# Number of PSUM banks in the attention phase's slot ring made a parameter and set to seven

A Trainium2 kernel in raw Bass, reviewed for correctness before it was run.

## The reference

~~~python
import numpy as np
import jax
import jax.numpy as jnp
def _softmax(x, axis=-1):
    return jax.nn.softmax(x, axis=axis)
def _gelu(x):
    return jax.nn.gelu(x, approximate=True)
def _silu(x):
    return jax.nn.silu(x)
def _sigmoid(x):
    return jax.nn.sigmoid(x)
def _layernorm(x, axis=-1, eps=1e-05):
    m = jnp.mean(x, axis=axis, keepdims=True)
    v = jnp.var(x, axis=axis, keepdims=True)
    return (x - m) / jnp.sqrt(v + eps)
def _scatter_add(tgt, idx, src, axis=0):
    return tgt.at[idx].add(src)
def _segment_sum(src, seg, n):
    return jax.ops.segment_sum(src, seg, n)
kernel_name = 'mk_decoder_postln_d1_seqx_r8_4d1f5e'
def setup_inputs(seed: int=0):
    np.random.seed(seed)
    _w = jnp.asarray
    def _rec_inputs():
        import jax
        import jax.numpy as jnp
        _rk = jax.random.key(seed)
        x = 7.22e-05 + 1 * jax.random.normal(jax.random.fold_in(_rk, 1), (32, 128, 128), jnp.float32)
        _lenS = 128 - jax.random.randint(jax.random.fold_in(_rk, 7), (32,), 0, max(1, 128 // 4) + 1, jnp.int32)
        _lenS2 = 128 - jax.random.randint(jax.random.fold_in(_rk, 8), (32,), 0, max(1, 128 // 4) + 1, jnp.int32)
        _ctx_1024P = jax.random.normal(jax.random.fold_in(_rk, 11), (32, 16, 128), jnp.float32)
        _ctx_1024c = jax.random.dirichlet(jax.random.fold_in(_rk, 511), 0.3 * jnp.ones((16,), jnp.float32), (32, 128))
        _ctx_1024t = jnp.einsum('bsk,bkd->bsd', _ctx_1024c, _ctx_1024P)
        _ctx_1024t = _ctx_1024t * jax.lax.rsqrt(jnp.mean(jnp.square(_ctx_1024t)) + 1e-12) * 0.953939
        ctx_1024 = 4.13588e-05 + 0.999923 * (_ctx_1024t + 0.3 * jax.random.normal(jax.random.fold_in(_rk, 611), (32, 128, 128), jnp.float32))
        _validS = jnp.arange(128)[None, :] < _lenS[:, None]
        _validS2 = jnp.arange(128)[None, :] < _lenS2[:, None]
        _causal = jnp.tril(jnp.ones((128, 128), dtype=bool))
        mask_BxS2_bf1 = jnp.ones((32, 128), dtype=bool)
        mask_BxS2_bk0 = jnp.logical_not(jnp.broadcast_to(_validS2[:, :], (32, 128)))
        return (x, ctx_1024, mask_BxS2_bf1, mask_BxS2_bk0)
    x, ctx_1024, mask_BxS2_bf1, mask_BxS2_bk0 = _rec_inputs()
    def _L0_attn_setup():
        import jax, jax.numpy as jnp
        import numpy as np
        from math import sqrt
        ROPE_BASE = 6000.0
        def _rope_tables(seq_len, rope_dim, dtype):
            inv_freq = 1.0 / ROPE_BASE ** (jnp.arange(0, rope_dim, 2, dtype=jnp.float32) / rope_dim)
            t = jnp.arange(seq_len, dtype=jnp.float32)
            freqs = jnp.outer(t, inv_freq)
            emb = jnp.concatenate([freqs, freqs], axis=-1)
            return (jnp.cos(emb).astype(dtype), jnp.sin(emb).astype(dtype))
        def _rotate_half(x):
            x1, x2 = jnp.split(x, 2, axis=-1)
            return jnp.concatenate([-x2, x1], axis=-1)
        key = jax.random.key(seed)
        k1, k2, k3 = jax.random.split(key, 3)
        B, S, D = (2, 256, 128)
        H, DK = (16, 64)
        x = jax.random.normal(k1, (B, S, D), dtype=jnp.float32)
        W_qkv = jax.random.normal(k2, (3, H, DK, D), dtype=jnp.float32) * 0.02
        W_o = jax.random.normal(k3, (D, H * DK), dtype=jnp.float32) * 0.02
        return {'x': x, 'W_qkv': W_qkv, 'W_o': W_o}
    _L0_attn_all = _L0_attn_setup()
    _L0_attn_in = {k: v for k, v in _L0_attn_all.items() if k in ('W_qkv', 'W_o')}
    del _L0_attn_all
    def _L0_xattn_setup():
        import jax, jax.numpy as jnp
        import numpy as np
        D_MODEL = 128
        N_HEADS = 16
        NUM_KV_HEADS = 4
        D_K = D_MODEL // N_HEADS
        ROPE_BASE = 10000.0
        def _apply_rope(x, dim, base=ROPE_BASE, position_offset=0):
            T = x.shape[2]
            dtype = x.dtype
            theta = base ** (-jnp.arange(0, dim, 2, dtype=dtype) / dim)
            positions = jnp.arange(position_offset, position_offset + T, dtype=dtype)[:, None]
            angles = positions * theta[None, :]
            sin = jnp.sin(angles)[None, None]
            cos = jnp.cos(angles)[None, None]
            x1 = x[..., :dim // 2]
            x2 = x[..., dim // 2:dim]
            return jnp.concatenate([x1 * cos - x2 * sin, x1 * sin + x2 * cos], axis=-1)
        key = jax.random.key(seed)
        ks = jax.random.split(key, 7)
        B, Tq, Tkv = (4, 256, 256)
        s = 1.0 / np.sqrt(D_MODEL)
        return {'query': jax.random.normal(ks[0], (B, Tq, D_MODEL), jnp.float32), 'key_value': jax.random.normal(ks[1], (B, Tkv, D_MODEL), jnp.float32), 'query_mask': jnp.ones((B, Tq), dtype=bool), 'kv_mask': jax.random.randint(ks[2], (B, Tkv), 0, 2) > 0, 'w_q': jax.random.normal(ks[3], (D_MODEL, D_MODEL), jnp.float32) * s, 'w_k': jax.random.normal(ks[4], (D_MODEL, NUM_KV_HEADS * D_K), jnp.float32) * s, 'w_v': jax.random.normal(ks[5], (D_MODEL, NUM_KV_HEADS * D_K), jnp.float32) * s, 'w_out': jax.random.normal(ks[6], (D_MODEL, D_MODEL), jnp.float32) * s}
    _L0_xattn_all = _L0_xattn_setup()
    _L0_xattn_in = {k: v for k, v in _L0_xattn_all.items() if k in ('w_q', 'w_k', 'w_v', 'w_out')}
    del _L0_xattn_all
    def _L0_ffn_setup():
        import jax, jax.numpy as jnp
        import numpy as np
        B, T, D, E, FF, K = (4, 128, 128, 8, 256, 2)
        SINKHORN_ITERS = 3
        def _sinkhorn(log_alpha, iters=SINKHORN_ITERS):
            for _ in range(iters):
                log_alpha = log_alpha - jax.nn.logsumexp(log_alpha, axis=-1, keepdims=True)
                log_alpha = log_alpha - jax.nn.logsumexp(log_alpha, axis=-2, keepdims=True)
            gates = jnp.exp(log_alpha)
            return gates / (jnp.sum(gates, axis=-1, keepdims=True) + 1e-08)
        key = jax.random.key(seed)
        ks = jax.random.split(key, 7)
        scale = 0.02
        return {'x': jax.random.normal(ks[0], (B, T, D), dtype=jnp.float32), 'router_w': jax.random.normal(ks[1], (E, D), dtype=jnp.float32) * scale, 'router_b': jnp.zeros((E,), dtype=jnp.float32), 'temperature': jnp.ones((1,), dtype=jnp.float32) * 0.5, 'wg': jax.random.normal(ks[2], (E, D, FF), dtype=jnp.float32) * scale, 'wp': jax.random.normal(ks[3], (E, D, FF), dtype=jnp.float32) * scale, 'wo': jax.random.normal(ks[4], (E, FF, D), dtype=jnp.float32) * scale}
    _L0_ffn_all = _L0_ffn_setup()
    _L0_ffn_in = {k: v for k, v in _L0_ffn_all.items() if k in ('router_w', 'router_b', 'temperature', 'wg', 'wp', 'wo')}
    del _L0_ffn_all
    return {'x': x, 'ctx_1024': ctx_1024, 'mask_BxS2_bf1': mask_BxS2_bf1, 'mask_BxS2_bk0': mask_BxS2_bk0, 'L0_attn_W_qkv': _L0_attn_in['W_qkv'], 'L0_attn_W_o': _L0_attn_in['W_o'], 'L0_xattn_w_q': _L0_xattn_in['w_q'], 'L0_xattn_w_k': _L0_xattn_in['w_k'], 'L0_xattn_w_v': _L0_xattn_in['w_v'], 'L0_xattn_w_out': _L0_xattn_in['w_out'], 'L0_ffn_router_w': _L0_ffn_in['router_w'], 'L0_ffn_router_b': _L0_ffn_in['router_b'], 'L0_ffn_temperature': _L0_ffn_in['temperature'], 'L0_ffn_wg': _L0_ffn_in['wg'], 'L0_ffn_wp': _L0_ffn_in['wp'], 'L0_ffn_wo': _L0_ffn_in['wo']}
def reference(x, ctx_1024, mask_BxS2_bf1, mask_BxS2_bk0, L0_attn_W_qkv, L0_attn_W_o, L0_xattn_w_q, L0_xattn_w_k, L0_xattn_w_v, L0_xattn_w_out, L0_ffn_router_w, L0_ffn_router_b, L0_ffn_temperature, L0_ffn_wg, L0_ffn_wp, L0_ffn_wo):
    import jax
    import jax.numpy as jnp
    def _L0_attn_ref(x, W_qkv, W_o):
        import jax, jax.numpy as jnp
        import numpy as np
        from math import sqrt
        ROPE_BASE = 6000.0
        def _rope_tables(seq_len, rope_dim, dtype):
            inv_freq = 1.0 / ROPE_BASE ** (jnp.arange(0, rope_dim, 2, dtype=jnp.float32) / rope_dim)
            t = jnp.arange(seq_len, dtype=jnp.float32)
            freqs = jnp.outer(t, inv_freq)
            emb = jnp.concatenate([freqs, freqs], axis=-1)
            return (jnp.cos(emb).astype(dtype), jnp.sin(emb).astype(dtype))
        def _rotate_half(x):
            x1, x2 = jnp.split(x, 2, axis=-1)
            return jnp.concatenate([-x2, x1], axis=-1)
        B, S, D = x.shape
        _, H, DK, _ = W_qkv.shape
        rope_dim = DK // 2
        qkv = jnp.einsum('bsm,qhdm->bqhsd', x, W_qkv)
        cos, sin = _rope_tables(S, rope_dim, x.dtype)
        qk = qkv[:, :2, :, :, :rope_dim]
        qk_rot = qk * cos + _rotate_half(qk) * sin
        qkv = qkv.at[:, :2, :, :, :rope_dim].set(qk_rot)
        Q, K, V = (qkv[:, 0], qkv[:, 1], qkv[:, 2])
        scores = jnp.einsum('bhqd,bhkd->bhqk', Q, K)
        causal = jnp.triu(jnp.ones((S, S), dtype=bool), k=1)
        scores = jnp.where(causal, -jnp.inf, scores) / sqrt(DK)
        attn = jax.nn.softmax(scores, axis=-1)
        out = jnp.einsum('bhqk,bhkd->bhqd', attn, V)
        out = out.transpose(0, 2, 1, 3).reshape(B, S, H * DK)
        return jnp.einsum('bsh,dh->bsd', out, W_o)
    def _L0_xattn_ref(query, key_value, query_mask, kv_mask, w_q, w_k, w_v, w_out):
        import jax, jax.numpy as jnp
        import numpy as np
        D_MODEL = 128
        N_HEADS = 16
        NUM_KV_HEADS = 4
        D_K = D_MODEL // N_HEADS
        ROPE_BASE = 10000.0
        def _apply_rope(x, dim, base=ROPE_BASE, position_offset=0):
            T = x.shape[2]
            dtype = x.dtype
            theta = base ** (-jnp.arange(0, dim, 2, dtype=dtype) / dim)
            positions = jnp.arange(position_offset, position_offset + T, dtype=dtype)[:, None]
            angles = positions * theta[None, :]
            sin = jnp.sin(angles)[None, None]
            cos = jnp.cos(angles)[None, None]
            x1 = x[..., :dim // 2]
            x2 = x[..., dim // 2:dim]
            return jnp.concatenate([x1 * cos - x2 * sin, x1 * sin + x2 * cos], axis=-1)
        B, Tq, _ = query.shape
        Tkv = key_value.shape[1]
        group = N_HEADS // NUM_KV_HEADS
        Q = (query @ w_q).reshape(B, Tq, N_HEADS, D_K).transpose(0, 2, 1, 3)
        K = (key_value @ w_k).reshape(B, Tkv, NUM_KV_HEADS, D_K).transpose(0, 2, 1, 3)
        V = (key_value @ w_v).reshape(B, Tkv, NUM_KV_HEADS, D_K).transpose(0, 2, 1, 3)
        K = _apply_rope(K, D_K)
        Q = _apply_rope(Q, D_K)
        K = jnp.repeat(K, group, axis=1)
        V = jnp.repeat(V, group, axis=1)
        attn_mask = kv_mask[:, None, None, :] & query_mask[:, None, :, None]
        scale = 1.0 / jnp.sqrt(jnp.asarray(D_K, Q.dtype))
        scores = jnp.einsum('bhqd,bhkd->bhqk', Q, K) * scale
        scores = jnp.where(attn_mask, scores, jnp.finfo(scores.dtype).min)
        probs = jax.nn.softmax(scores, axis=-1)
        out = jnp.einsum('bhqk,bhkd->bhqd', probs, V)
        out = out.transpose(0, 2, 1, 3).reshape(B, Tq, D_MODEL)
        return out @ w_out
    def _L0_ffn_ref(x, router_w, router_b, temperature, wg, wp, wo):
        import jax, jax.numpy as jnp
        import numpy as np
        B, T, D, E, FF, K = (4, 128, 128, 8, 256, 2)
        SINKHORN_ITERS = 3
        def _sinkhorn(log_alpha, iters=SINKHORN_ITERS):
            for _ in range(iters):
                log_alpha = log_alpha - jax.nn.logsumexp(log_alpha, axis=-1, keepdims=True)
                log_alpha = log_alpha - jax.nn.logsumexp(log_alpha, axis=-2, keepdims=True)
            gates = jnp.exp(log_alpha)
            return gates / (jnp.sum(gates, axis=-1, keepdims=True) + 1e-08)
        temp = jnp.maximum(temperature, 0.1)
        scores = (jnp.einsum('btd,ed->bte', x, router_w) + router_b) / temp
        gates = _sinkhorn(scores)
        topk_vals, topk_idx = jax.lax.top_k(gates, K)
        topk_gates = topk_vals / (jnp.sum(topk_vals, axis=-1, keepdims=True) + 1e-08)
        g = jax.nn.relu(jnp.einsum('btd,edf->btef', x, wg))
        p = jnp.einsum('btd,edf->btef', x, wp)
        all_out = jnp.einsum('btef,efd->bted', g * p, wo)
        gathered = jnp.take_along_axis(all_out, topk_idx[..., None], axis=2)
        expert_out = jnp.sum(gathered * topk_gates[..., None], axis=2)
        return x + expert_out
    x = _layernorm(x + _L0_attn_ref(x, L0_attn_W_qkv, L0_attn_W_o), axis=-1)
    x = _layernorm(x + _L0_xattn_ref(x, ctx_1024, mask_BxS2_bf1, mask_BxS2_bk0, L0_xattn_w_q, L0_xattn_w_k, L0_xattn_w_v, L0_xattn_w_out), axis=-1)
    x = _layernorm(x + _L0_ffn_ref(x, L0_ffn_router_w, L0_ffn_router_b, L0_ffn_temperature, L0_ffn_wg, L0_ffn_wp, L0_ffn_wo), axis=-1)
    return x
_drawn_inputs = setup_inputs
def setup_inputs(seed=0):
    import zlib
    import numpy as np
    out = dict(_drawn_inputs(seed))
    spreads = {'L0_ffn_router_b': (0.0, 0.8)}
    factors = {'L0_ffn_router_w': 8.0, 'L0_ffn_wg': 8.0, 'L0_ffn_wp': 8.0, 'L0_ffn_wo': 8.0}
    for name, (base, spread) in spreads.items():
        noise = np.random.default_rng([zlib.crc32(name.encode()), seed]).standard_normal(out[name].shape)
        drawn = base * np.exp(spread * noise) if base else spread * noise
        out[name] = jnp.asarray(drawn.astype(out[name].dtype))
    for name, factor in factors.items():
        out[name] = (out[name] * factor).astype(out[name].dtype)
    return out
~~~

## The kernel before

This version passed the check below.

Parts that the change does not touch are left out, as marked.

~~~python
from contextlib import ExitStack
import numpy as np
import concourse.bass as bass
from concourse import mybir
F32 = mybir.dt.float32
F32R = mybir.dt.float32r
BF16 = mybir.dt.bfloat16
U8 = mybir.dt.uint8
ALU = mybir.AluOpType
ACT = mybir.ActivationFunctionType
AX_X = mybir.AxisListType.X
B, S, D = 32, 128, 128
H, DK = 16, 64
ROPE = DK // 2
XH, XG, XK = 16, 4, 8
GRP = XH // XG
E, FF = 8, 256
QKV = 3 * H * DK
COLS = 512
CH = H * DK // D
EPS = 1e-5
CAUSAL = -1.0e30
BIG = float(2.0 ** 127)
FB = 4
SINKHORN_ITERS = 3
class Ring:
    def __init__(self, sem, name, banks, fills):
        self.banks = banks
        self.n = len(banks)
        self.per = [len(range(k, fills, self.n)) for k in range(self.n)]
        self.filled = [sem(f"{name}_filled{k}") for k in range(self.n)]
        self.drained = [sem(f"{name}_drained{k}") for k in range(self.n)]
    def bank(self, fill):
        return self.banks[fill % self.n]
    def count(self, b, fill):
        return b * self.per[fill % self.n] + fill // self.n + 1
class SlotRing:
    def __init__(self, sem, order):
        self.order = order
        self.at = {name: i for i, name in enumerate(order)}
        self.filled = [sem(f"bank_filled{k}") for k in range(8)]
        self.drained = [sem(f"bank_drained{k}") for k in range(8)]
        self.first_full = 3
    def bank(self, name):
        return self.at[name] % 8
    def count(self, s, name):
        i = self.at[name]
        if not isinstance(s, int):
            per = len(range(i % 8, len(self.order), 8))
            return s * per + (self.count(self.first_full, name) - per * self.first_full)
        total = 0
        for slot in range(s + 1):
            for j in range(i % 8, len(self.order) if slot < s else i + 1, 8):
                if 0 <= slot - STAGE[self.order[j][0]] < B:
                    total += 1
        return total
STAGE = {"f": 0, "k": 1, "a": 2, "c": 3}
def wait(eng, sem, value):
    if isinstance(value, int) and value <= 0:
        return
    eng.wait_ge(sem, value)
def decoder_layer(nc, x, ctx, qmask, kpad, cosq, sinq, xcos, xsin, ident_d, causal_d, gsel_d, wqkv, wo, xwq, xwkv, xwo,
                  rw, rb, temp, eidx, fwg, fwp, fwo, out):
    with ExitStack() as whole:
        def sem(name):
            return whole.enter_context(nc.semaphore(name))
        def keep(name, shape, dt=F32):
            return whole.enter_context(nc.sbuf_tensor(name, shape, dt))
        ps = whole.enter_context(nc.psum_tensor("ps", [128, 8, COLS], F32))
        x2_all = keep("x2_all", [128, B, D])
        x2T_hi = keep("x2T_hi", [128, B * S], F32R)
        x2T_lo = keep("x2T_lo", [128, B * S], F32R)
        logits = keep("logits", [128, B, E])
        ident = keep("ident", [128, 128])
        mhalf = keep("mhalf", [128, FB])
        scratch = keep("scratch", [128, 1])
        eps = keep("eps", [128, FB])
        temp_sb = keep("temp_sb", [128, 1])
        eidx_sb = keep("eidx_sb", [128, E])
        attention_phase(nc, sem, ps, x2_all, x2T_hi, x2T_lo, logits, ident, mhalf, eps, scratch, x, ctx, qmask, kpad, cosq, sinq,
                        xcos, xsin, ident_d, causal_d, gsel_d, wqkv, wo, xwq, xwkv, xwo, rw, rb,
                        [(temp_sb[:], temp), (eidx_sb[:], eidx)])
        ffn_phase(nc, sem, ps, x2_all, x2T_hi, x2T_lo, logits, ident, mhalf, eps, scratch, temp_sb, eidx_sb, fwg, fwp, fwo, out)
def attention_phase(nc, sem, ps, x2_all, x2T_hi, x2T_lo, logits, ident, mhalf, eps, scratch, x, ctx, qmask, kpad, cosq, sinq,
                    xcos, xsin, ident_d, causal_d, gsel_d, wqkv, wo, xwq, xwkv, xwo, rw, rb, also_loaded):
    with ExitStack() as phase:
        def sb(name, shape, dt=F32):
            return phase.enter_context(nc.sbuf_tensor(name, shape, dt))
        w_hi = sb("w_hi", [128, QKV], F32R)
        w_lo = sb("w_lo", [128, QKV], F32R)
        wo_sb = sb("wo_sb", [128, CH, D])
        xwq_sb = sb("xwq_sb", [128, XH * XK])
        xwkv_sb = sb("xwkv_sb", [128, 2 * XG * XK])
        xwo_sb = sb("xwo_sb", [128, D])
        rw_sb = sb("rw_sb", [128, E])
        rb_sb = sb("rb_sb", [128, E])
        identb = sb("identb", [128, 128], BF16)
        causal = sb("causal", [128, 4, 128], BF16)
        causal_f = sb("causal_f", [128, 128])
        gsel = sb("gsel", [128, XG])
        cos_sb = sb("cos_sb", [128, ROPE])
        sin_sb = sb("sin_sb", [128, ROPE])
        xcos_sb = sb("xcos_sb", [128, XH + XG, XK])
        xsin_sb = sb("xsin_sb", [128, XH + XG, XK])
        qm_u8 = sb("qm_u8", [128, B], U8)
        kp_u8 = sb("kp_u8", [128, B], U8)
        qm_all = sb("qm_all", [128, B])
        kb_all = sb("kb_all", [128, B])
        xf = [sb(f"xf{p}", [128, D]) for p in range(2)]
        xT_hi = sb("xT_hi", [128, S], F32R)
        xT_lo = sb("xT_lo", [128, S], F32R)
        qk = sb("qk", [128, 2 * H, DK])
        qk_sin = sb("qk_sin", [128, 2 * H, ROPE])
        qk_cos = sb("qk_cos", [128, 2 * H, ROPE])
        qT = [sb(f"qT{p}", [128, CH, S]) for p in range(2)]
        kT = [sb(f"kT{p}", [128, CH, S]) for p in range(2)]
        v = [sb(f"v{p}", [128, H * DK]) for p in range(2)]
        prob = sb("prob", [128, 4, 4, S])
        probT = sb("probT", [128, 4, 4, S])
        negmax = sb("negmax", [128, 4, 4])
        sums = sb("sums", [128, 4, 4])
        recip = sb("recip", [128, 4, 4])
        oT = sb("oT", [128, CH, S])
        xres = [sb(f"xres{p}", [128, D]) for p in range(2)]
        y1 = sb("y1", [128, D])
        st1 = sb("st1", [128, 6])
        mv1 = sb("mv1", [128, 2])
        ve1 = sb("ve1", [128, 1])
        rstd1 = sb("rstd1", [128, 1])
        x1 = sb("x1", [128, D])
        x1c = [sb(f"x1c{p}", [128, D]) for p in range(2)]
        cx = [sb(f"cx{p}", [128, D]) for p in range(2)]
        xcT = sb("xcT", [128, 2, S])
        xt1 = sb("xt1", [128, XH + XG, XK])
        xt2 = sb("xt2", [128, XH + XG, XK])
        xr = sb("xr", [128, XH + XG, XK])
        qm = sb("qm", [128, 1])
        xq_pad = sb("xq_pad", [128, GRP, 128], F32R)
        xk_pad = sb("xk_pad", [128, 128], F32R)
        xqT = sb("xqT", [128, GRP, S], F32R)
        xkT = sb("xkT", [128, XG, S], F32R)
        xv = [sb(f"xv{p}", [128, XG, 32]) for p in range(2)]
        xmax = sb("xmax", [128, GRP, XG])
        xprob = sb("xprob", [128, GRP, XG, S])
        xprobT = sb("xprobT", [128, GRP, XG, S])
        xoT = sb("xoT", [128, GRP, S])
        xrec = sb("xrec", [128, GRP, XG])
        xo = sb("xo", [128, XH * XK])
        xonT = sb("xonT", [128, S])
        y2 = sb("y2", [128, D])
        st2 = sb("st2", [128, 6])
        mv2 = sb("mv2", [128, 2])
        ve2 = sb("ve2", [128, 1])
        rstd2 = sb("rstd2", [128, 1])
        x2 = sb("x2", [128, D])
        x2T = sb("x2T", [128, S])
        xq_parts = xq_pad[:].rearrange("p c (g r) -> p (c g) r", g=XG)[:, :, 0:3 * (XK + 1)].rearrange("p h (a k) -> p h a k", a=3)
        xk_parts = xk_pad[:].rearrange("p (g r) -> p g r", g=XG)[:, :, 0:3 * (XK + 1)].rearrange("p g (a k) -> p g a k", a=3)
        ring = SlotRing(sem, [
            "c.PT0", "f.XT", "c.PT1", "c.PT2", "k.S0", "k.S1", "f.Q0", "a.T",
            "c.PT3", "f.Q1", "k.S2", "k.S3", "a.QKV", "k.PT0", "f.Q2", "c.OT",
            "f.Q3", "f.Q4", "k.PT1", "c.O", "f.Q5", "k.PT2", "a.QT", "a.KT",
            "c.T", "f.T0", "k.PT3", "c.Y", "k.OT0", "a.S0", "f.T1", "a.S1",
            "k.OT1", "f.T2", "f.T3", "a.S2", "a.S3", "c.XT", "k.Y", "c.R"])
        w_loaded = sem("w_loaded")
        ident_loaded = sem("ident_loaded")
        wqkv_loaded = [sem(f"wqkv_loaded{half}") for half in range(2)]
        const_ready = sem("const_ready")
        masks_made = sem("masks_made")
        w_hi_ready = sem("w_hi_ready")
        w_lo_ready = [sem(f"w_lo_ready{half}") for half in range(2)]
        xf_loaded = [sem(f"xf_loaded{p}") for p in range(2)]
        xres_loaded = [sem(f"xres_loaded{p}") for p in range(2)]
        cx_loaded = [sem(f"cx_loaded{p}") for p in range(2)]
        x_hi_ready = sem("x_hi_ready")
        sin_done = sem("sin_done")
        cos_done = sem("cos_done")
        roped = sem("roped")
        maxed = sem("maxed")
        summed = sem("summed")
        normed = sem("normed")
        st1_ready = sem("st1_ready")
        mv1_ready = sem("mv1_ready")
        ve1_ready = sem("ve1_ready")
        rstd1_ready = sem("rstd1_ready")
        x1_ready = sem("x1_ready")
        xt_ready = sem("xt_ready")
        xr_ready = sem("xr_ready")
        xhi_ready = sem("xhi_ready")
        xlo_ready = sem("xlo_ready")
        xmaxed = sem("xmaxed")
        xrec_ready = sem("xrec_ready")
        st2_ready = sem("st2_ready")
        mv2_ready = sem("mv2_ready")
        ve2_ready = sem("ve2_ready")
        rstd2_ready = sem("rstd2_ready")
        x2_ready = sem("x2_ready")
        x2_hi_ready = sem("x2_hi_ready")
        x2_split = sem("x2_split")
        small = [(wo_sb[:], wo.rearrange("(c p) n -> p c n", p=128)), (xwq_sb[:], xwq), (xwkv_sb[:], xwkv),
                 (xwo_sb[:], xwo), (rw_sb[:], rw), (rb_sb[:], rb), (cos_sb[:], cosq), (sin_sb[:], sinq),
                 (xcos_sb[:].rearrange("p h k -> p (h k)"), xcos), (xsin_sb[:].rearrange("p h k -> p (h k)"), xsin),
                 (qm_u8[:], qmask), (kp_u8[:], kpad), (causal_f[:], causal_d), (gsel[:], gsel_d)] + also_loaded
        stage = [qk[:].rearrange("p h k -> p (h k)")[:, 0:QKV // 2], prob[:].rearrange("p a b c -> p (a b c)")[:, 0:QKV // 2]]
        def slots(eng, slot):
            for s in range(4):
                slot(s, s % 2, s, s - 1, s - 2, s - 3)
            with eng.Fori(2, B // 2) as turn:
                for p in range(2):
                    s = 2 * turn + p
                    slot(s, p, s, s - 1, s - 2, s - 3)
            for s in range(B, B + 3):
                slot(s, s % 2, s, s - 1, s - 2, s - 3)
        def loads(b, parity):
            return 8 * b + 16 - 8 * parity
        def on(b):
            return not isinstance(b, int) or 0 <= b < B
        def bank(name, n=COLS):
            return ps[:, ring.bank(name), 0:n]
        def filled(eng, s, name):
            eng.wait_ge(ring.filled[ring.bank(name)], ring.count(s, name))
        def drained(eng, s, name):
            eng.wait_ge(ring.drained[ring.bank(name)], ring.count(s, name))
        block = phase.enter_context(nc.Block())
        @block.sync
        def _(sp):
            for half in range(2):
                sp.dma_start(stage[half], wqkv[:, half * QKV // 2:(half + 1) * QKV // 2]).then_inc(wqkv_loaded[half], 16)
                if half == 0:
                    sp.dma_start(ident[:], ident_d).then_inc(ident_loaded, 16)
            def slot(s, p, f, k, a, c):
                q = 1 - p
                if on(f):
                    wait(sp, x_hi_ready, f - 1)
                    sp.dma_start(xf[p][:], x[bass.ds(f, 1), :, :].rearrange("a s d -> s (a d)")).then_inc(xf_loaded[p], 16)
                if isinstance(s, int) and s == 0:
                    for dst, src in small:
                        sp.dma_start(dst, src).then_inc(w_loaded, 16)
                if on(k):
                    wait(sp, st1_ready, k - 1)
                    sp.dma_start(xres[q][:], x[bass.ds(k, 1), :, :].rearrange("a s d -> s (a d)")).then_inc(xres_loaded[q], 16)
                    wait(sp, xt_ready, k - 1)
                    sp.dma_start(cx[q][:], ctx[bass.ds(k, 1), :, :].rearrange("a s d -> s (a d)")).then_inc(cx_loaded[q], 16)
            slots(sp, slot)
        @block.gpsimd
        def _(pool):
            nc.gpsimd.memset(mhalf[:], -0.5)
            nc.gpsimd.memset(eps[:], EPS)
            nc.gpsimd.memset(xq_pad[:].bitcast(F32), 0.0)
            nc.gpsimd.memset(xk_pad[:].bitcast(F32), 0.0)
            for p in range(2):
                nc.gpsimd.memset(xv[p][:], 0.0).then_inc(const_ready, 1)
            pool.wait_ge(const_ready, 2)
            for p in range(2):
                nc.gpsimd.memset(xv[p][:, :, XK:XK + 1], 1.0).then_inc(const_ready, 1)
            part = slice(QKV // 2, QKV)
            pool.wait_ge(w_hi_ready, 2)
            nc.gpsimd.tensor_tensor(w_lo[:, part], stage[1], w_hi[:, part].bitcast(F32),
                                    ALU.subtract).then_inc(w_lo_ready[1], 1)
            pool.wait_ge(w_loaded, 16 * len(small))
            def norm_fill(b, n):
                pool.wait_ge(summed, 4 * b + n + 1)
                nc.gpsimd.tensor_tensor(prob[:, n], prob[:, n], recip[:, n, :, None].broadcast_to([128, 4, S]),
                                        ALU.mult).then_inc(normed, 1)
            def rope_sin(s, n):
                drained(pool, s, f"f.Q{n}")
                part = qk[:, 8 * n:8 * n + 8, 0:ROPE].rearrange("p h (a i) -> p h a i", a=2)
                sines = qk_sin[:, 8 * n:8 * n + 8, :].rearrange("p h (a i) -> p h a i", a=2)
                for side in range(2):
                    table = sin_sb[:, None, side * ROPE // 2:(side + 1) * ROPE // 2].broadcast_to([128, 8, ROPE // 2])
                    last = nc.gpsimd.tensor_tensor(sines[:, :, side, :], part[:, :, 1 - side, :], table, ALU.mult)
                last.then_inc(sin_done, 1)
            def rope_add(b, n):
                pool.wait_ge(sin_done, 4 * b + n + 1)
                pool.wait_ge(cos_done, 4 * b + n + 1)
                nc.gpsimd.tensor_tensor(qk[:, 8 * n:8 * n + 8, 0:ROPE], qk_cos[:, 8 * n:8 * n + 8, :],
                                        qk_sin[:, 8 * n:8 * n + 8, :], ALU.add).then_inc(roped, 1)
            def cross_add(b):
                pool.wait_ge(xt_ready, b + 1)
                nc.gpsimd.tensor_tensor(xr[:], xt1[:], xt2[:], ALU.add).then_inc(xr_ready, 1)
            def rstd(b, mv, ve, out_, mv_ready, ve_ready, done):
                pool.wait_ge(mv_ready, b + 1)
                nc.gpsimd.tensor_tensor(ve[:], mv[:, 1:2], eps[:, 0:1], ALU.add).then_inc(ve_ready, 1)
                pool.wait_ge(ve_ready, b + 1)
                nc.gpsimd.tensor_tensor(out_[:], ve[:], mhalf[:, 0:1], ALU.pow).then_inc(done, 1)
            def slot(s, p, f, k, a, c):
                if on(a):
                    rstd(a, mv1, ve1, rstd1, mv1_ready, ve1_ready, rstd1_ready)
                if on(f):
                    rope_sin(s, 0)
                if on(k):
                    norm_fill(k, 0)
                if on(f):
                    rope_add(f, 0)
                    rope_sin(s, 1)
                if on(k):
                    norm_fill(k, 1)
                if on(a):
                    cross_add(a)
                if on(k):
                    norm_fill(k, 2)
                    norm_fill(k, 3)
                if on(f):
                    rope_sin(s, 2)
                    rope_add(f, 1)
                    rope_sin(s, 3)
                    rope_add(f, 2)
                if on(c):
                    rstd(c, mv2, ve2, rstd2, mv2_ready, ve2_ready, rstd2_ready)
                if on(f):
                    rope_add(f, 3)
            slots(pool, slot)
        @block.scalar
        def _(act):
            def copy(s, name, dst, scale=1.0, n=COLS):
                filled(act, s, name)
                nc.scalar.activation(dst, bank(name, n), ACT.Copy, scale=scale).then_inc(ring.drained[ring.bank(name)], 1)
            nc.scalar.preload_act_table_set("natural_log_exp_and_others")
            for half in range(2):
                act.wait_ge(wqkv_loaded[half], 16)
                nc.scalar.activation(w_hi[:, half * QKV // 2:(half + 1) * QKV // 2], stage[half],
                                     ACT.Copy).then_inc(w_hi_ready, 1)
            def exp_fill(s, b, n):
                name = f"k.S{n}"
                act.wait_ge(maxed, 4 * b + n + 1)
                for j in range(4):
                    last = nc.scalar.activation(prob[:, n, j, :], bank(name)[:, j * S:(j + 1) * S], ACT.Exp,
                                                bias=negmax[:, n, j:j + 1], accum_out=sums[:, n, j:j + 1])
                last.then_inc(ring.drained[ring.bank(name)], 1)
            def xexp_fill(s, b, n):
                name = f"a.S{n}"
                act.wait_ge(xmaxed, 4 * b + n + 1)
                for g in range(XG):
                    last = nc.scalar.activation(xprob[:, n, g, :], bank(name)[:, g * S:(g + 1) * S], ACT.Exp,
                                                bias=xmax[:, n, g:g + 1])
                last.then_inc(ring.drained[ring.bank(name)], 1)
            def q_copy(s, n):
                if isinstance(s, int) and s == 0 and n == 0:
                    act.wait_ge(w_lo_ready[0], 1)
                copy(s, f"f.Q{n}", qk[:, 8 * n:8 * n + 8, :].rearrange("p h k -> p (h k)"), DK ** -0.5 if n < 2 else 1.0)
            def cross_hi(b):
                act.wait_ge(xr_ready, b + 1)
                nc.scalar.activation(xq_parts[:, :, 0:2, 0:XK], xr[:, 0:XH, None, :].broadcast_to([128, XH, 2, XK]),
                                     ACT.Copy, scale=qm[:, 0:1])
                nc.scalar.activation(xk_parts[:, :, 0:3:2, 0:XK], xr[:, XH:XH + XG, None, :].broadcast_to([128, XG, 2, XK]),
                                     ACT.Copy).then_inc(xhi_ready, 1)
            def slot(s, p, f, k, a, c):
                if on(c):
                    copy(s, "c.PT2", xprobT[:, 2].rearrange("p j s -> p (j s)"))
                if on(f):
                    filled(act, s, "f.XT")
                    nc.scalar.activation(xT_hi[:], bank("f.XT", S), ACT.Copy).then_inc(x_hi_ready, 1)
                if on(c):
                    copy(s, "c.PT1", xprobT[:, 1].rearrange("p j s -> p (j s)"))
                if on(f):
                    q_copy(s, 0)
                if on(k):
                    exp_fill(s, k, 0)
                    exp_fill(s, k, 1)
                if on(f):
                    q_copy(s, 1)
                if on(k):
                    exp_fill(s, k, 2)
                    exp_fill(s, k, 3)
# ... lines 365 to 387 left out
                if on(k):
                    copy(s, "k.OT1", oT[:, 4:8, :].rearrange("p c s -> p (c s)"))
                if on(a):
                    xexp_fill(s, a, 1)
                if on(f):
                    copy(s, "f.T3", kT[p][:, 4:8, :].rearrange("p c s -> p (c s)"))
                if on(a):
                    xexp_fill(s, a, 2)
                    xexp_fill(s, a, 3)
            slots(act, slot)
        @block.vector
        def _(dve):
            def copy(s, name, dst, n=COLS):
                filled(dve, s, name)
                nc.vector.tensor_copy(dst, bank(name, n)).then_inc(ring.drained[ring.bank(name)], 1)
            part = slice(0, QKV // 2)
# ... lines 404 to 406 left out
            def make_constants():
                dve.wait_ge(w_loaded, 16 * len(small))
                nc.vector.tensor_copy(qm_all[:], qm_u8[:])
                nc.vector.tensor_copy(identb[:], ident[:])
# ... lines 411 to 414 left out
            def scores_max(s, name, dst, done):
                filled(dve, s, name)
                nc.vector.tensor_reduce(dst, bank(name).rearrange("p (j s) -> p j s", j=4), AX_X, ALU.max,
                                        negate=True).then_inc(done, 1)
# ... lines 419 to 425 left out
            def residual(s, name, y, old, st, done):
                filled(dve, s, name)
                nc.vector.tensor_tensor(y[:], bank(name, D), old[:], ALU.add).then_inc(ring.drained[ring.bank(name)], 1)
                drained(dve, s, name)
# ... lines 430 to 439 left out
            def x_lo(s, b):
                dve.wait_ge(x_hi_ready, b + 1)
                nc.vector.tensor_tensor(xT_lo[:], bank("f.XT", S), xT_hi[:].bitcast(F32),
                                        ALU.subtract).then_inc(ring.drained[ring.bank("f.XT")], 1)
            def cross_k(s):
                filled(dve, s, "a.KT")
                nc.vector.tensor_tensor(xkT[:], bank("a.KT", S)[:, None, :].broadcast_to([128, XG, S]),
                                        gsel[:, :, None].broadcast_to([128, XG, S]), ALU.mult)\
                    .then_inc(ring.drained[ring.bank("a.KT")], 1)
            def divide(s, b):
                filled(dve, s, "c.O")
                o = bank("c.O").rearrange("p (c g r) -> p c g r", c=GRP, g=XG)
                nc.vector.reciprocal(xrec[:], o[:, :, :, XK]).then_inc(xrec_ready, 1)
# ... lines 453 to 456 left out
            def split_x2(s, b):
                drained(dve, s, "c.XT")
                hi = x2T_hi[:, bass.ds(b * S, S)]
                nc.vector.tensor_copy(hi, x2T[:]).then_inc(x2_hi_ready, 1)
                dve.wait_ge(x2_hi_ready, b + 1)
                nc.vector.tensor_tensor(x2T_lo[:, bass.ds(b * S, S)], x2T[:], hi.bitcast(F32), ALU.subtract).then_inc(x2_split, 1)
            def add_bias(s, b):
                filled(dve, s, "c.R")
                nc.vector.tensor_tensor(logits[:, bass.ds(b, 1), :].rearrange("p a e -> p (a e)"),
                                        bank("c.R", E), rb_sb[:], ALU.add).then_inc(ring.drained[ring.bank("c.R")], 1)
            def cross_rope(s, b, p):
                filled(dve, s, "a.QKV")
                flat = bank("a.QKV", (XH + XG) * XK)
                src = flat.rearrange("p (h a i) -> p h a i", a=2, i=XK // 2)
# ... lines 471 to 480 left out
            def cross_lo(b):
# ... lines 482 to 487 left out
                nc.vector.tensor_copy(xq_parts[:, :, 0, XK], qm[:, 0:1].broadcast_to([128, XH])).then_inc(xlo_ready, 1)
            def slot(s, p, f, k, a, c):
                if on(a):
                    dve.wait_ge(xres_loaded[p], loads(a, p))
# ... lines 492 to 511 left out
                if on(k):
                    recip_fill(s, 0)
                    scores_max(s, "k.S2", negmax[:, 2, :], maxed)
                    scores_max(s, "k.S3", negmax[:, 3, :], maxed)
                    recip_fill(s, 1)
                if on(a):
# ... lines 518 to 548 left out
                if on(a):
                    scores_max(s, "a.S2", xmax[:, 2, :], xmaxed)
                if on(c):
                    copy(s, "c.XT", x2T[:], n=S)
                if on(a):
                    scores_max(s, "a.S3", xmax[:, 3, :], xmaxed)
                if on(f):
                    copy(s, "f.T2", kT[p][:, 0:4, :].rearrange("p c s -> p (c s)"))
                if on(c):
                    split_x2(s, c)
                    add_bias(s, c)
            slots(dve, slot)
        @block.tensor
        def _(pe):
            def transpose(dst, src):
                return nc.tensor.transpose(dst, src, ident[:])
            pe.wait_ge(ident_loaded, 16)
            def slot(s, p, f, k, a, c):
                q = 1 - p
                def free(name):
                    wait(pe, ring.drained[ring.bank(name)], ring.count(s, name) - 1)
                    return bank(name)
                def done(name, last):
                    last.then_inc(ring.filled[ring.bank(name)], 1)
                def x_transpose():
                    pe.wait_ge(xf_loaded[p], loads(f, p))
                    done("f.XT", transpose(free("f.XT")[:, 0:S], xf[p][:]))
                def qkv(n):
                    if n == 0:
                        drained(pe, s, "f.XT")
                    if isinstance(s, int) and s == 0 and n in (0, 3):
                        pe.wait_ge(w_lo_ready[n // 3], 1)
# ... lines 581 to 683 left out
                def x2_transpose():
                    pe.wait_ge(x2_ready, c + 1)
                    done("c.XT", transpose(free("c.XT")[:, 0:S], x2[:]))
                def router():
                    drained(pe, s, "c.XT")
                    done("c.R", nc.tensor.matmul(free("c.R")[:, 0:E], x2T[:], rw_sb[:], start=True, stop=True))
                if isinstance(s, int) and s == 1:
                    pe.wait_ge(w_loaded, 16 * len(small))
                    pe.wait_ge(masks_made, 1)
                    pe.wait_ge(const_ready, 4)
# ... lines 694 to 761 left out
                if on(c):
                    router()
            slots(pe, slot)
def ffn_phase(nc, sem, ps, x2_all, x2T_hi, x2T_lo, logits, ident, mhalf, eps, scratch, temp_sb, eidx_sb, fwg, fwp, fwo, out):
    NF = E * FF // 128
    with ExitStack() as phase:
        def sb(name, shape, dt=F32):
            return phase.enter_context(nc.sbuf_tensor(name, shape, dt))
# ... lines 770 to 824 left out
        def later(g):
            return not isinstance(g, int) or g > 0
        EARLY_PE, EARLY_DVE = 4, 6
        HALVES = [(i, slice(half * E * FF // 2, (half + 1) * E * FF // 2)) for half in range(2) for i in range(2)]
        DS, AS, PS = 6, 4, 2
# ... lines 830 to 867 left out
        def _(act):
# ... lines 869 to 872 left out
            def relu(g, n):
                act.wait_ge(up.filled[(2 * n) % 4], up.count(g, 2 * n))
                wait(act, up.drained[(2 * n + 1) % 4], up.count(g, 2 * n + 1) - 1)
                nc.scalar.activation(gs[n % 2][:], ps[:, up.bank(2 * n), :], ACT.Relu).then_inc(up.drained[(2 * n) % 4], 1)
# ... lines 877 to 899 left out
            def group(g):
                for n in range(0 if later(g) else EARLY_PE, NF):
                    relu(g, n)
            groups(act, group)
        @block.vector
        def _(dve):
# ... lines 906 to 911 left out
            def spread(t, r):
                return t[:, r, None].broadcast_to([128, r.stop - r.start, E])
            def gates_of(r):
                link(nc.vector.tensor_reduce(rsum[:, r], ex[:, r], AX_X, ALU.add))
# ... lines 916 to 918 left out
            def top_expert(r, i):
                src = gates if i == 0 else dif
                idx = eidx_sb[:, None, :].broadcast_to([128, r.stop - r.start, E])
                link(nc.vector.tensor_reduce(top[i][:, r], src[:, r], AX_X, ALU.max))
# ... lines 923 to 934 left out
            def hidden(g, n):
                dve.wait_ge(up.filled[(2 * n + 1) % 4], up.count(g, 2 * n + 1))
                dve.wait_ge(up.drained[(2 * n) % 4], up.count(g, 2 * n))
                if n % 2 == 0:
                    wait(dve, down.filled[(n // 2) % 2], down.count(g, n // 2) - 1)
                nc.vector.tensor_tensor(h[n % 4][:], ps[:, up.bank(2 * n + 1), :], gs[n % 2][:], ALU.mult)\
                    .then_inc(up.drained[(2 * n + 1) % 4], 1)
# ... lines 942 to 944 left out
            for it in range(SINKHORN_ITERS):
                if it == 0:
                    sc_step.then_inc(sk_scaled, 1)
                    dve.wait_ge(sk_scaled, 1)
                    src = la[:]
                else:
                    dve.wait_ge(sk_pe, PS * it)
                    src = again.rearrange("p (b e) -> p b e", b=B)
# ... lines 953 to 977 left out
            def combine(g, e):
                dve.wait_ge(down.filled[e % 2], down.count(g, e))
                wait(dve, acc_done, (E + 1) * g + (e if e >= 2 else e - 1))
                nc.vector.tensor_tensor(part[e % 2][:], ps[:, down.bank(e), :].rearrange("p (b d) -> p b d", b=FB),
                                        wts[:, bass.ds(g * FB, FB), e:e + 1].broadcast_to([128, FB, D]), ALU.mult)\
# ... lines 983 to 1025 left out
        def _(pe):
            def expert_up(g, n):
                if not later(g) and n in (0, NF // 2):
                    pe.wait_ge(f_lo, 2 if n == 0 else 4)
                cols = slice(n * 128, (n + 1) * 128)
                hi, lo = x2T_hi[:, bass.ds(g * FB * S, FB * S)], x2T_lo[:, bass.ds(g * FB * S, FB * S)]
                for i in range(2):
# ... lines 1033 to 1036 left out
                    nc.tensor.matmul(dst, w_hi[i][:, cols], lo, start=False, stop=False)
                    nc.tensor.matmul(dst, w_hi[i][:, cols], hi, start=False, stop=True).then_inc(up.filled[fill % 4], 1)
            def expert_down(g, e):
                for n in (2 * e, 2 * e + 1):
                    pe.wait_ge(up.drained[(2 * n + 1) % 4], up.count(g, 2 * n + 1))
                wait(pe, down.drained[e % 2], down.count(g, e) - 1)
                for b in range(FB):
                    for n in (2 * e, 2 * e + 1):
                        last = nc.tensor.matmul(ps[:, down.bank(e), b * D:(b + 1) * D], h[n % 4][:, b * S:(b + 1) * S],
                                                wo_sb[:, n, :], start=(n % 2 == 0), stop=(n % 2 == 1))
                last.then_inc(down.filled[e % 2], 1)
            for it in range(SINKHORN_ITERS):
                pe.wait_ge(sk_dve, 2 + DS * it + 4)
# ... lines 1050 to 1074 left out
def _tables():
# ... lines 1076 to 1086 left out
    xcos = np.concatenate([np.tile(xc * scale, (1, XH)), np.tile(xc, (1, XG))], axis=1)
    xsin = np.concatenate([np.tile(xs * scale, (1, XH)), np.tile(xs, (1, XG))], axis=1)
    causal = np.where(np.arange(S)[None, :] > np.arange(S)[:, None], f(CAUSAL), f(0.0))
    eidx = np.tile(np.arange(E, dtype=f) - f(E), (128, 1))
    rows = np.arange(128)
    gsel = rows[:, None] // 32 == np.arange(XG)[None, :]
    return [a.astype(f) for a in (cosq, sinq, xcos, xsin, np.eye(128), causal, gsel, eidx)]
def kernel(**inputs):
    import concourse.bacc as bacc
# ... lines 1096 to 1113 left out
    args = [nc.dram_tensor(f"in_{k}", v.shape, mybir.dt.from_np(v.dtype), kind="ExternalInput").ap() for k, v in arrays.items()]
    args.append(nc.dram_tensor("out_y", (B, S, D), F32, kind="ExternalOutput").ap())
    decoder_layer(nc, *args)
    r = run_bass_kernel_spmd(nc, [{f"in_{k}": v for k, v in arrays.items()}], core_ids=[0])
    return r.results[0]["out_y"]
~~~

## The change

The attention phase hands out PSUM banks from one fixed list of forty fills per pipeline slot, with the bank count written as 8 throughout `SlotRing`. The change passes the bank count to `SlotRing` and derives banks, semaphores and fill counts from it. It then runs the ring on banks 0 to 6, so that bank 7 is left unused in this phase. Fill order, consumers and the FFN phase stay as they were.

~~~diff
--- before.py
+++ after.py
@@ -34,24 +34,25 @@
         return self.banks[fill % self.n]
     def count(self, b, fill):
         return b * self.per[fill % self.n] + fill // self.n + 1
 class SlotRing:
-    def __init__(self, sem, order):
+    def __init__(self, sem, order, banks):
         self.order = order
+        self.n = banks
         self.at = {name: i for i, name in enumerate(order)}
-        self.filled = [sem(f"bank_filled{k}") for k in range(8)]
-        self.drained = [sem(f"bank_drained{k}") for k in range(8)]
+        self.filled = [sem(f"bank_filled{k}") for k in range(banks)]
+        self.drained = [sem(f"bank_drained{k}") for k in range(banks)]
         self.first_full = 3
     def bank(self, name):
-        return self.at[name] % 8
+        return self.at[name] % self.n
     def count(self, s, name):
         i = self.at[name]
         if not isinstance(s, int):
-            per = len(range(i % 8, len(self.order), 8))
+            per = len(range(i % self.n, len(self.order), self.n))
             return s * per + (self.count(self.first_full, name) - per * self.first_full)
         total = 0
         for slot in range(s + 1):
-            for j in range(i % 8, len(self.order) if slot < s else i + 1, 8):
+            for j in range(i % self.n, len(self.order) if slot < s else i + 1, self.n):
                 if 0 <= slot - STAGE[self.order[j][0]] < B:
                     total += 1
         return total
 STAGE = {"f": 0, "k": 1, "a": 2, "c": 3}
@@ -160,9 +161,9 @@
             "c.PT0", "f.XT", "c.PT1", "c.PT2", "k.S0", "k.S1", "f.Q0", "a.T",
             "c.PT3", "f.Q1", "k.S2", "k.S3", "a.QKV", "k.PT0", "f.Q2", "c.OT",
             "f.Q3", "f.Q4", "k.PT1", "c.O", "f.Q5", "k.PT2", "a.QT", "a.KT",
             "c.T", "f.T0", "k.PT3", "c.Y", "k.OT0", "a.S0", "f.T1", "a.S1",
-            "k.OT1", "f.T2", "f.T3", "a.S2", "a.S3", "c.XT", "k.Y", "c.R"])
+            "k.OT1", "f.T2", "f.T3", "a.S2", "a.S3", "c.XT", "k.Y", "c.R"], 7)
         w_loaded = sem("w_loaded")
         ident_loaded = sem("ident_loaded")
         wqkv_loaded = [sem(f"wqkv_loaded{half}") for half in range(2)]
         const_ready = sem("const_ready")
~~~

## The check

The check is the build for the chip, then a run in the instruction-level simulator with its race detector on. The run must end, and the outputs must be finite and agree with the reference within bounds. The ways it can end:

A. it passes
B. a data race: two accesses to the same memory (SBUF, PSUM or DRAM) that nothing orders, a PSUM bank conflict among them
C. a semaphore race: a wait that different increments can meet, or an increment or clear that is not ordered with a wait and can change what the wait sees
D. deadlock or hang: instructions wait on each other for ever, whether the build finds the cycle, the simulator stops, or the run times out
E. NaN or inf turns up in an output or on the way
F. wrong values: finite, but they differ from the reference by more than the check allows
G. a read of memory that was never written or still holds another tile's data, or an access out of bounds
H. the build refuses the kernel: no space, an operand or instruction that the hardware rules do not allow, or a check of the builder such as low-precision accumulation
I. the chip stops the program with an error

## The review, before the run

**Counts.** Forty fills over seven banks give six fills per slot on banks 0–4 and five on banks 5–6. Every 8 inside `SlotRing` became `self.n`: `bank`, `per` and both ranges in `count`. For a register `s`, `count(3) + per*(s-3)` is exact because all four stages run for slots 3–31. The loop covers slots 4–31, and slots 0–3 and 32–34 use the integer path. `s - 1` is at least 3 inside the loop. The largest count is about 200. Safe.

**Wrap between slots.** Forty is not a multiple of seven, so the reuse distance at the wrap is 5 for five banks:
- `c.PT0` follows `a.S2`, `f.XT` follows `a.S3`, and `c.PT1` follows `c.XT`.
- `c.PT2` follows `k.Y`, and `k.S0` follows `c.R`.
- `k.S1` follows `f.T2` and `f.Q0` follows `f.T3`, both at distance 12.

ACT and DVE drain all of these in the slot that filled them, except `k.Y`. Its residual appears to open the next DVE slot, since `dve.wait_ge(xres_loaded[p], loads(a, p))` is the first line there. That residual needs only the previous slot's fill and a DMA already issued. `c.PT2` can therefore wait on it, although ACT's first copy is `c.PT2`. No cycle.

**Reuse inside a slot.** Fill i now waits for drain i-7; before, fill i+1 did. A new deadlock needs drain i-7 to depend on fill i itself or on other work that PE issues behind that wait.
- `f.Q1`←`c.PT1` and `k.S2`←`c.PT2`: these are among ACT's first copies. Safe.
- `k.S3`←`k.S0`: ACT runs `exp_fill(s, k, 0)` before S2 and S3, and DVE takes maxima in order. Safe.
- `c.PT3`←`f.XT`: `qkv(0)` already waits `drained(pe, s, "f.XT")`. Safe.
- `f.Q2`←`a.T`, `a.S1`←`c.T`, `f.T2`←`k.PT3`: an earlier fill already needs that data; for `a.S0`←`a.QT` the fill itself does. Safe.
- `a.S2`←`k.OT0`, `a.S3`←`a.S0`, `c.XT`←`f.T1`, `c.R`←`k.OT1`: the visible tails of ACT and DVE place these drains first. Safe.
- `a.QKV`←`k.S1`: ACT's drain is printed, the DVE maximum that it waits for is not; `c.O`←`a.QKV`, `c.T`←`f.Q4`, `c.Y`←`f.Q5`: the drain order sits in omitted lines. A cycle needs a consumer to run seven places out of fill order. The largest visible inversion is four, `f.T2` after `c.XT`.

**Orderings the old ring gave for free.** Within a full slot the new waits imply the old ones, because PE issues in order. Two waits move later: `f.XT` no longer waits for `f.T2`, and `c.PT1` no longer waits for `f.T3`. `k.S0` reads `kT` from `f.T2`. In slot 32 no f fills exist, so the eight-bank ring gave no such wait there; the passing version must have waited explicitly. The same edge-slot argument covers `xprob` into `c.PT3` (slot 34), `oT` into `k.Y` (slot 1) and `probT` into `k.OT1` (slot 1). `k.OT0` presumably shares that last code.

**Bank and semaphore races.** Each name keeps one bank across slots. PE's `free` waits for every earlier drain of that bank, and consumers wait on `filled` or on a semaphore derived from it. Increments from ACT and DVE on one `drained` semaphore are therefore chained through PE. This is the per-bank guarding that the Trainium skill's PSUM page asks for.

**Rest.** `ps` still has eight banks; bank 7 merely idles. Two fewer semaphores are allocated. Arithmetic, dtypes and SBUF use are unchanged. The FFN rings have their own semaphores.

**Least trusted place:** the omitted drain order around `f.Q4`/`f.Q5` against `c.T`/`c.Y`, together with the assumption that PE's omitted calls follow the list. Either failing would most likely give a deadlock.

A 0.79, B 0.04, C 0.02, D 0.11, E 0.005, F 0.02, G 0.01, H 0.004, I 0.001

Forecast: A

## The result

The version passed the check. It also gave the right result on a Trainium2 chip.

## Which parts matter

Each of these was run through the same check:

- the change without its part at lines 49 to 49 (from `per = len(range(i % 8, len(self.order), 8))`) of the kernel before: failed with a data race ("PsumBankConflict: PSUM bank conflict (core 0): PE WRITE(ps) and the earlier Activation READ(ps) both use PSUM bank 0, partitions 0-31, and nothing orders them: the earlier instruction is Activation instruction #134 and engine PE is only synchronized with Activation instructions through #129. Two engines may not access one 2048-byte PSUM bank within the same 32-partition quadrant at the same time, reads included and whether or not their bytes overlap (here partitions 0-127 on Activation and 0-127 on PE): the bank is one single-ported RAM per partition and")
- the change without its part at lines 53 to 53 (from `for j in range(i % 8, len(self.order) if slot < s else i + 1, 8):`) of the kernel before: deadlocked ("DeadlockException: Deadlock detected! / simulate(): machine quiescent with 64 timeline(s) still parked — deadlock: /   core 0 I-1058: parked on SemWait { wait: SyncWait { sync_type: semaphore, id: 109, ant_name: Some("bank_drained2"), wait_mode: sem_ge_imm, wait_value: Some(2), wait_reg: None }, receive_overhead_ns: 7 }")

## Why

The version holds because `SlotRing` now uses one modulus everywhere. `bank` picks the bank and semaphore pair with `self.at[name] % self.n`, and both branches of `count` step by `self.n`. A fill's wait value therefore counts the increments that really land on that semaphore. The two runs with a part left out show what each branch of `count` protects.

**Register branch, `per`.** With seven banks, forty fills put six on banks 0 to 4 and five on banks 5 and 6. With the old line 49, `per` is 5 for every name. Banks 5 and 6 stay right. On banks 0 to 4 the value falls one short for each slot past slot 3.

Take `c.PT0` on bank 0, whose names are `c.PT0`, `a.T`, `f.Q2`, `k.PT2`, `k.OT0` and `a.S2`. Slots 0 to 2 put 1, 3 and 5 fills there, so `count(3, "c.PT0")` is 10. In slot 4 (`turn` = 2, `p` = 0) the true count is 16, and `free` asks for 15. The fifteenth drain is that of slot 3's `a.S2`. With `per` at 5, `free` asks for 14, the drain of `k.OT0`.

PE could then write `c.PT0` while `xexp_fill` still reads `a.S2`. The run reported this kind of pair: a PE write against an earlier Activation read on PSUM bank 0, with nothing ordering them. The message does not name the fill or the trip.

**Integer branch, the inner `range`.** With the old line 53, `count` walks the list by eights while the semaphores belong to seven banks. In slot 0 only f fills exist.

`f.Q1` is index 9, on bank 2. Walking from `9 % 8` = 1 counts `f.XT` and `f.Q1`, which gives 2. `f.XT` is really on bank 1. `f.Q1` is also the first bank-2 fill in slot 0 by list order.

In PE's order, `free("f.Q1")` comes before the fill. It now asks for one drain of bank 2, and no bank-2 fill comes earlier to produce it. PE holds itself up, and every consumer behind it starves.

`rope_sin(s, 1)` on Pool then waits `drained(pool, s, "f.Q1")` with value 2. The deadlock report prints a wait on `bank_drained2` with value 2. It does not name the engine, so assigning it to Pool is a reading; other waits could carry the same value.

**The wrap.** Forty is not a multiple of seven, so five banks are reused after only five fills at the slot boundary. `c.PT0` waits for `a.S2` and `c.PT2` for `k.Y`. The waits still name the last fill of the same bank, so the short distance costs slack and not order. The check ended without a deadlock.

**Orderings the old ring gave.** `f.XT` no longer waits for `f.T2`, nor `c.PT1` for `f.T3`; those waits moved to `k.S1` and `f.Q0`. `k.S0` reads `kT` from `f.T2`. In slot 32 the old ring's reuse waits did not touch bank 1, since all five of its names are f fills. For `f.T2` some other wait must already have covered this. For `f.T3` that argument fails, since the old `c.PT1` still waited for it in slot 32; there the new `c.PT0` waits for `a.S2`, which ACT drains after it copies `f.T3`. The passing race detector agrees.

**Not settled.** The lines that carry many of the drains are left out, so freedom from deadlock is shown by the run and not by the printed code. Six or fewer banks, or another fill order: not run. Whether bank 7 is touched elsewhere in this phase is not shown.

## On a chip

The version also gave the right result on a Trainium2 chip, so the values are settled for the run that was made. The Trainium skill's PSUM page says colliding engines are not arbitrated, and that reads near the edge of the overlap can be wrong even without the error. Safety under other timings therefore rests on the waits in the code and on the race detector, more than on one good chip run.

## The review in hindsight

The forecast was right. The deciding step was the count check: six fills on banks 0 to 4, five on banks 5 and 6, every 8 replaced, and the register form exact because all stages run for slots 3 to 31. The two runs with a part left out failed in exactly the two branches it checked.

The slot-32 argument was also sound for `f.T2` and `k.S0`; it does not reach `f.T3`, for which the old ring did wait in slot 32, at `c.PT1`. For `f.T2` it replaced a guess about lost orderings with a case in which the old ring gave no wait either.

There is a wider gap. The reuse list names 16 of the 33 pairs inside a slot. Pairs such as `k.PT3`←`c.O`, `f.T3`←`c.Y` and `k.Y`←`a.S1` were covered only by the blanket line that a cycle needs a consumer seven places out of order. That line considers one engine's order at a time, and chains across engines were not worked through.

## What to carry to other kernels

When a ring's size becomes a parameter, find every place that uses the old number: the choice of bank, the choice of semaphore, the fills per round and the running count. Here one leftover 8 gave a bank conflict and another gave a deadlock. If the list length is not a multiple of the ring size, work out the fills per round for each bank separately, and check the first loop trip with real numbers. A wait that is too low can let a write overtake a read, and a wait that counts another bank's fills may never be met.
